# A change to a kernel

A Trainium2 kernel in Tile for eight cores. Each change is traced through the code before it is run; then its result is given, and at the end why.

## The inputs

From the reference program:

~~~python
kernel_name = 'mk_macaron_d1_jaxref_r4_f91575'
~~~

The reference program's inputs, by name, type and shape, before any split over the cores:

~~~text
L0_attn_x: bfloat16 [8, 1024, 256]
L0_attn_W_kv: bfloat16 [256, 64]
L0_attn_g_kv: bfloat16 [64]
L0_attn_W_kdec: bfloat16 [64, 256]
L0_attn_W_vdec: bfloat16 [64, 256]
L0_attn_W_q: bfloat16 [256, 128]
L0_attn_W_qdec: bfloat16 [128, 256]
L0_attn_W_krope: bfloat16 [256, 512]
L0_attn_W_qrope: bfloat16 [128, 512]
L0_attn_W_o: bfloat16 [256, 256]
L0_ffn_W: bfloat16 [256, 256]
L0_ffn_b: bfloat16 [256]
L0_ffn_R: bfloat16 [8, 256]
L0_ffn_A: bfloat16 [8, 16, 256]
L0_ffn_B: bfloat16 [8, 256, 16]
~~~

## The kernel

This version passes the check below.

~~~python
import ml_dtypes
import numpy as np
import concourse.bass as bass
from concourse import mybir
ACT = mybir.ActivationFunctionType
ALU = mybir.AluOpType
AX = mybir.AxisListType
F32 = mybir.dt.float32
BF = mybir.dt.bfloat16
T = 1024
D = 256
NH = 16
NT = 8
QB = 256
NB = 4
E = 8
SCALE = 1.0 / float(np.sqrt(48.0))
REC_LO = 2.0 ** -60
REC_HI = 2.0 ** 60
GROUPS = [list(range(8))]
def input_shard_spec():
    return {"L0_attn_x": (("core_a", "core_b", "hbm"), None, None)}
def _table():
    inv = 1.0 / 10000.0 ** (np.arange(0, 32, 2, dtype=np.float32) / 32)
    fr = np.outer(np.arange(T, dtype=np.float32), inv)
    tab = np.concatenate([np.cos(fr), np.cos(fr), -np.sin(fr), np.sin(fr)], -1)
    return np.ascontiguousarray(
        tab.reshape(NT, 128, 64).transpose(1, 0, 2).reshape(128, NT * 64)
    ).astype(ml_dtypes.bfloat16)
def kernel(tc, ins, outs):
    nc = tc.nc
    PE, V, S, G, SP = nc.tensor, nc.vector, nc.scalar, nc.gpsimd, nc.sync
    out = outs[0]
    x = ins["L0_attn_x"]
    g = {k.replace("L0_attn_", "").replace("L0_ffn_", "f"): v for k, v in ins.items()}
    S.preload_act_table_set("natural_log_exp_and_others")
    tab_d = nc.inline_tensor(_table(), name="rope_tab")
    tb_d = nc.inline_tensor(
        np.tile(-4e-6 * np.arange(8, dtype=np.float32), (128, 1)), name="tb_tab"
    )
    from contextlib import ExitStack
    with ExitStack() as es:
        cpool = es.enter_context(tc.sbuf_pool(name="const", bufs=1))
        wpool = es.enter_context(tc.sbuf_pool(name="work", bufs=3))
        ppool = es.enter_context(tc.sbuf_pool(name="probs", bufs=6))
        ps_s = es.enter_context(tc.psum_pool(name="ps_s", bufs=2))
        ps_a = es.enter_context(tc.psum_pool(name="ps_a", bufs=1))
        ps_m = es.enter_context(tc.psum_pool(name="ps_m", bufs=3))
        def ct(shape, dt, name):
            return cpool.tile(shape, dt, name=name)
        def wt(shape, dt, name):
            return wpool.tile(shape, dt, name=name, tag=name)
        def mbank(dt):
            return ps_m.tile([128, 512 if dt == F32 else 1024], dt, name="m", tag="m")
        ident = ct([128, 128], BF, "ident")
        G.memset(ident[:], 1.0)
        G.affine_select(
            ident[:], ident[:], pattern=[[1, 128]], compare_op=ALU.is_equal,
            fill=0.0, base=0, channel_multiplier=-1,
        )
        x_sb = ct([128, NT, D], BF, "x_sb")
        def load_x(b, eng):
            eng.dma_start(
                out=x_sb[:, 2 * b : 2 * b + 2, :],
                in_=x[0, b * QB : (b + 1) * QB, :].rearrange("(t p) d -> p t d", p=128),
            )
        load_x(0, SP)
        w_ld = ct([128, 2, 256], BF, "w_ld")
        SP.dma_start(out=w_ld[:], in_=g["fW"].rearrange("(c p) d -> p c d", p=128))
        a_ld = ct([128, 256], BF, "a_ld")
        SP.dma_start(out=a_ld[:], in_=g["fA"].rearrange("e r d -> (e r) d"))
        r_ld = ct([8, 256], BF, "r_ld")
        SP.dma_start(out=r_ld[:], in_=g["fR"][:, :])
        load_x(1, SP)
        tb = ct([128, 8], F32, "tb")
        G.dma_start(out=tb[:], in_=tb_d[:])
        b_ld = ct([128, 2, E, 16], BF, "b_ld")
        for c in range(2):
            S.dma_start(
                out=b_ld[:, c, :, :],
                in_=g["fB"][:, c * 128 : (c + 1) * 128, :].rearrange("e p r -> p e r"),
            )
        bias_row = ct([128, 512], BF, "bias_row")
        V.memset(bias_row[:], 0.0)
        SP.dma_start(out=bias_row[0:1, 0:256], in_=g["fb"].rearrange("(o d) -> o d", o=1))
        SP.dma_start(out=bias_row[0:1, 256:512], in_=g["fb"].rearrange("(o d) -> o d", o=1))
        wq = ct([128, 2, 128], BF, "wq")
        SP.dma_start(out=wq[:], in_=g["W_q"].rearrange("(c p) d -> p c d", p=128))
        wkv = ct([128, 2, 64], BF, "wkv")
        SP.dma_start(out=wkv[:], in_=g["W_kv"].rearrange("(c p) d -> p c d", p=128))
        gkv = ct([64, 1], BF, "gkv")
        G.dma_start(out=gkv[:], in_=g["g_kv"].rearrange("(p o) -> p o", o=1))
        wkd_l = ct([64, 512], BF, "wkd_l")
        G.dma_start(out=wkd_l[:, 0:256], in_=g["W_kdec"][:, :])
        G.dma_start(out=wkd_l[:, 256:512], in_=g["W_vdec"][:, :])
        wkr = ct([128, 2, 512], BF, "wkr")
        SP.dma_start(out=wkr[:], in_=g["W_krope"].rearrange("(c p) d -> p c d", p=128))
        tab = ct([128, NT, 64], BF, "tab")
        SP.dma_start(out=tab[:].rearrange("p t d -> p (t d)"), in_=tab_d[:])
        wqr = ct([128, 512], BF, "wqr")
        G.dma_start(out=wqr[:], in_=g["W_qrope"][:, :])
        wqd = ct([128, 256], BF, "wqd")
        G.dma_start(out=wqd[:], in_=g["W_qdec"][:, :])
        load_x(2, SP)
        load_x(3, SP)
        wo = ct([128, 2, 256], BF, "wo")
        SP.dma_start(out=wo[:], in_=g["W_o"].rearrange("(c p) o -> p c o", p=128))
        ones_row = ct([128, 128], BF, "ones_row")
        V.memset(ones_row[:], 0.0)
        V.memset(ones_row[0:1, :], 0.5)
        eps5 = ct([128, 1], F32, "eps5")
        V.memset(eps5[:], 1e-5)
        eps6 = ct([128, 1], F32, "eps6")
        V.memset(eps6[:], 1e-6)
        x1 = ct([128, NT, D], BF, "x1")
        qP = ct([128, 8, T], BF, "qP")
        kP = ct([128, 8, T], BF, "kP")
        gkvf = ct([64, 1], F32, "gkvf")
        G.tensor_copy(gkvf[:], gkv[:])
        vaug = ct([128, NT, NH, 32], BF, "vaug")
        G.memset(vaug[:, :, :, 16:32], 1.0)
        tms = {}
        for nm in "kq":
            for par in range(2):
                t_ = ct([128, 16, 64], BF, f"tm{nm}{par}")
                G.memset(t_[:, :, 48:64], 0.0)
                tms[nm, par] = t_
        kvs = []
        for par in range(2):
            t_ = ct([128, 2, 128], BF, f"kvn{par}")
            G.memset(t_[:, :, 64:128], 0.0)
            kvs.append(t_)
        kvT = ct([128, T], BF, "kvT")
        qcT = ct([128, T], BF, "qcT")
        recs = ct([128, NB, 4, 2, 4], F32, "recs")
        bad_in = ct([128, 8, 8], BF, "bad_in")
        bad_i = ct([1, 1], mybir.dt.int32, "bad_i")
        ones_c = ct([128, 1], BF, "ones_c")
        V.memset(ones_c[:], 1.0)
        banks = [3]
        def need(n=1):
            while banks[0] < n:
                yield 0.1
            banks[0] -= n
        def free():
            banks[0] += 1
        wcat = ct([128, 2, 392], BF, "wcat")
        bT = ct([128, 256], BF, "bT")
        wkd = ct([128, 512], BF, "wkd")
        V.memset(wkd[64:128, :], 0.0)
        def prep_w():
            pts = []
            yield from need(2)
            for c in range(2):
                pt = mbank(BF)
                pts.append(pt)
                for oc in range(2):
                    PE.transpose(
                        pt[:, oc * 128 : oc * 128 + 128],
                        w_ld[:, oc, c * 128 : c * 128 + 128],
                        ident[:],
                    )
                PE.transpose(pt[:, 256:384], a_ld[:, c * 128 : c * 128 + 128], ident[:])
                PE.transpose(
                    pt[:, 384:392], r_ld[:, c * 128 : c * 128 + 128], ident[0:8, 0:8]
                )
            yield 0.6
            for c in range(2):
                S.copy(wcat[:, c, 256:392], pts[c][:, 256:392])
            for c in range(2):
                S.mul(wcat[:, c, 0:256], pts[c][:, 0:256], 0.5)
                free()
            yield 0.1
        def prep_b():
            yield from need()
            pt = mbank(BF)
            for oc in range(2):
                PE.transpose(
                    pt[:, oc * 128 : oc * 128 + 128],
                    b_ld[:, oc, :, :].rearrange("p e r -> p (e r)"),
                    ident[:],
                )
            yield 0.5
            S.mul(bT[:], pt[:, 0:256], 0.5)
            free()
            yield 0.1
        def prep_kd():
            G.tensor_scalar_mul(wkd[0:64, :], wkd_l[:], gkvf[:])
            yield 0.1
        def _ix(b, t):
            if isinstance(t, slice):
                return slice(2 * b + t.start, 2 * b + t.stop)
            return 2 * b + t
        def layernorm(xin, res):
            mv = wt([128, 2, 2], F32, "mv")
            sts = [wt([128, 6], F32, f"st{t}") for t in range(2)]
            for t in range(2):
                V.bn_stats(sts[t][:], xin(t))
            for t in range(2):
                V.bn_aggr(mv[:, t, :], sts[t][:])
            yield 1.0
            rs = wt([128, 2], F32, "rs")
            S.activation(rs[:], mv[:, :, 1], ACT.Ln, bias=eps5[:])
            S.activation(rs[:], rs[:], ACT.Exp, scale=-0.5)
            yield 0.6
            xn = wt([128, 2, D], BF, "xn")
            for t in range(2):
                V.tensor_scalar(
                    xn[:, t, :], xin(t), mv[:, t, 0:1], rs[:, t : t + 1],
                    op0=ALU.subtract, op1=ALU.mult,
                )
            yield 0.6
            yield from need()
            pt = mbank(BF)
            ptv = pt[:, 0:512].rearrange("p (t c k) -> p t c k", t=2, c=2)
            for t in range(2):
                for c in range(2):
                    PE.transpose(
                        ptv[:, t, c, :], xn[:, t, c * 128 : c * 128 + 128], ident[:]
                    )
            yield 0.6
            xt = wt([128, 2, 2, 128], BF, "xt")
            V.tensor_copy(xt[:], ptv)
            free()
            res.append(xt)
            yield 0.45
        def ffn(xin, dst):
            res = []
            yield from layernorm(xin, res)
            xt = res[0]
            yield from need()
            pa = mbank(F32)
            hl = pa[:, 0:272].rearrange("p (t c) -> p t c", t=2)
            pgt = pa[:, 272:400].bitcast(BF).rearrange("p (t k) -> p t k", t=2)
            for t in range(2):
                for c in range(2):
                    PE.matmul(
                        hl[:, t, :], xt[:, t, c, :], wcat[:, c, 256:392],
                        start=(c == 0), stop=(c == 1),
                    )
            yield 0.6
            lg = wt([128, 2, E], F32, "lg")
            m8 = wt([128, 2, E], F32, "m8")
            V.tensor_tensor(
                lg[:], hl[:, :, 128:136], tb[:].unsqueeze(1).to_broadcast([128, 2, E]),
                op=ALU.add,
            )
            yield 0.2
            for t in range(2):
                V.max(m8[:, t, :], lg[:, t, :])
            yield 0.25
            d = wt([128, 2, E], F32, "d")
            V.tensor_tensor(
                d[:], lg[:], m8[:, :, 0:1].to_broadcast([128, 2, E]), op=ALU.subtract
            )
            msk = wt([128, 2, E], F32, "msk")
            V.tensor_tensor(
                msk[:], lg[:], m8[:, :, 1:2].to_broadcast([128, 2, E]), op=ALU.is_ge
            )
            yield 0.25
            e = wt([128, 2, E], F32, "e")
            S.activation(e[:], d[:], ACT.Exp)
            yield 0.3
            em = wt([128, 2, E], F32, "em")
            V.tensor_tensor(em[:], e[:], msk[:], op=ALU.mult)
            ss = wt([128, 2], F32, "ss")
            V.reduce_sum(ss[:], e[:], axis=AX.X)
            yield 0.2
            s2 = wt([128, 2], F32, "s2")
            V.reduce_sum(s2[:], em[:], axis=AX.X)
            yield 0.2
            V.scalar_tensor_tensor(s2[:], ss[:], 1e-6, s2[:], op0=ALU.mult, op1=ALU.add)
            yield 0.2
            r = wt([128, 2], F32, "r")
            V.reciprocal(r[:], s2[:])
            yield 0.2
            gh = wt([128, 2, 128], BF, "gh")
            for t in range(2):
                V.scalar_tensor_tensor(
                    gh[:, t, :].rearrange("p (e r) -> p e r", e=E),
                    hl[:, t, 0:128].rearrange("p (e r) -> p e r", e=E),
                    r[:, t : t + 1],
                    em[:, t, :].unsqueeze(2).to_broadcast([128, E, 16]),
                    op0=ALU.mult, op1=ALU.mult,
                )
            yield from need()
            py = mbank(F32)
            PE.matmul(py[:], ones_row[:], bias_row[:], start=True, stop=False)
            for t in range(2):
                for c in range(2):
                    PE.matmul(
                        py[:, t * 256 : t * 256 + 256], xt[:, t, c, :], wcat[:, c, 0:256],
                        start=False, stop=False,
                    )
            yield 0.5
            for t in range(2):
                PE.transpose(pgt[:, t, :], gh[:, t, :], ident[:])
            yield 0.45
            ghT = wt([128, 2, 128], BF, "ghT")
            V.tensor_copy(ghT[:], pgt)
            free()
            yield 0.35
            for t in range(2):
                PE.matmul(
                    py[:, t * 256 : t * 256 + 256], ghT[:, t, :], bT[:],
                    start=False, stop=(t == 1),
                )
            yield 0.6
            V.tensor_tensor(
                dst, xin(slice(0, 2)), py[:].rearrange("p (t d) -> p t d", t=2), op=ALU.add
            )
            free()
            yield 0.8
        def rope(b, t, nm, xt):
            early = b < 2
            tt = 2 * b + t
            ts = slice(tt * 128, tt * 128 + 128)
            dstP = kP if nm == "k" else qP
            cosb = tab[:, tt, 0:32].unsqueeze(1).to_broadcast([128, 16, 32])
            sinb = (
                tab[:, tt, 32:64]
                .rearrange("p (s d) -> p s d", s=2)
                .unsqueeze(1)
                .to_broadcast([128, 16, 2, 16])
            )
            cp = S.copy if early else V.tensor_copy
            tm = tms[nm, tt % 2]
            yield from need()
            raw = mbank(F32)
            if nm == "k":
                for c in range(2):
                    PE.matmul(
                        raw[:], xt[:, t, c, :], wkr[:, c, :],
                        start=(c == 0), stop=(c == 1),
                    )
            else:
                PE.matmul(raw[:], qcT[:, ts], wqr[:], start=True, stop=True)
            yield 0.6
            m1 = wt([128, 512], BF, "m1")
            m2 = wt([128, 512], BF, "m2")
            if early:
                rw = wt([128, 512], BF, "rw")
                S.copy(rw[:], raw[:])
                free()
                yield 0.65
            else:
                rw = raw
            V.tensor_tensor(
                m1[:].rearrange("p (h d) -> p h d", d=32),
                rw[:].rearrange("p (h d) -> p h d", d=32),
                cosb, op=ALU.mult,
            )
            V.tensor_tensor(
                m2[:].rearrange("p (h s d) -> p h s d", s=2, d=16),
                rw[:].rearrange("p (h s d) -> p h s d", s=2, d=16)[:, :, ::-1, :],
                sinb, op=ALU.mult,
            )
            if not early:
                free()
            yield from need()
            pc = mbank(F32)
            if nm == "k":
                PE.matmul(pc[:], kvT[:, ts], wkd[:], start=True, stop=True)
            else:
                PE.matmul(pc[:, 0:256], qcT[:, ts], wqd[:], start=True, stop=True)
            yield 1.3
            (V if early else G).tensor_tensor(
                tm[:, :, 0:32],
                m1[:].rearrange("p (h d) -> p h d", d=32),
                m2[:].rearrange("p (h d) -> p h d", d=32),
                op=ALU.add,
            )
            cp(tm[:, :, 32:48], pc[:, 0:256].rearrange("p (h d) -> p h d", d=16))
            if nm == "k":
                cp(
                    vaug[:, tt, :, 0:16],
                    pc[:, 256:512].rearrange("p (h d) -> p h d", d=16),
                )
            free()
            yield (0.6 if early else 1.3)
            yield from need()
            pt = mbank(BF)
            ptv = pt[:].rearrange("p (x k) -> p x k", x=8)
            for p in range(8):
                PE.transpose(
                    ptv[:, p, :],
                    tm[:, 2 * p : 2 * p + 2, :].rearrange("p a e -> p (a e)"),
                    ident[:],
                )
            yield 0.9
            (S.copy if early and nm == "k" else V.tensor_copy)(dstP[:, :, ts], ptv)
            free()
            yield 0.8
        def proj(b):
            early = b < 2
            gapr = 1.3 if early else 2.0
            t0 = b * QB
            tok = slice(t0, t0 + QB)
            res = []
            yield from layernorm(lambda t: x1[:, _ix(b, t), :], res)
            xt = res[0]
            xtv = xt[:].rearrange("p t c k -> p c t k")
            yield from need()
            pq = mbank(F32)
            pk = pq[:, 256:384].rearrange("p (t k) -> p t k", t=2)
            pkt = pq[:, 384:512].bitcast(BF).rearrange("p (t k) -> p t k", t=2)
            for t in range(2):
                for c in range(2):
                    PE.matmul(
                        pk[:, t, :], xt[:, t, c, :], wkv[:, c, :],
                        start=(c == 0), stop=(c == 1),
                    )
            for c in range(2):
                PE.matmul(
                    pq[:, 0:256].rearrange("p (t k) -> p t k", t=2), wq[:, c, :], xtv[:, c],
                    start=(c == 0), stop=(c == 1),
                )
            yield 0.9
            kmv = wt([128, 2, 2], F32, "kmv")
            sts = [wt([128, 6], F32, f"kst{t}") for t in range(2)]
            (S.copy if early else V.tensor_copy)(qcT[:, tok], pq[:, 0:256])
            for t in range(2):
                V.bn_stats(sts[t][:], pk[:, t, :])
            for t in range(2):
                V.bn_aggr(kmv[:, t, :], sts[t][:])
            for t in range(2):
                spawn(f"rq{b}{t}", rope(b, t, "q", xt), 0.6 + gapr * t)
                spawn(f"rk{b}{t}", rope(b, t, "k", xt), 0.6 + gapr * (2 + t))
            yield 0.6
            ms = wt([128, 2], F32, "ms")
            V.tensor_tensor(ms[:], kmv[:, :, 0], kmv[:, :, 0], op=ALU.mult)
            yield 0.2
            V.tensor_tensor(ms[:], ms[:], kmv[:, :, 1], op=ALU.add)
            yield 0.2
            S.activation(ms[:], ms[:], ACT.Ln, bias=eps6[:])
            S.activation(ms[:], ms[:], ACT.Exp, scale=-0.5)
            yield 0.6
            kvn = kvs[b % 2]
            for t in range(2):
                V.tensor_scalar_mul(kvn[:, t, 0:64], pk[:, t, :], ms[:, t : t + 1])
            yield 0.5
            for t in range(2):
                PE.transpose(pkt[:, t, :], kvn[:, t, :], ident[:])
            yield 0.45
            V.tensor_copy(kvT[:, tok], pkt.rearrange("p t k -> p (t k)"))
            free()
            yield 0.3
        LAG = 3
        def attention(b, res):
            att = wt([128, 2, NH, 16], BF, "att")
            res.append(att)
            pend = []
            def av(grp, kb, q0, prv, acc, last):
                for j in range(4):
                    PE.matmul(
                        acc[32 * j : 32 * j + 32, q0:QB],
                        vaug[:, kb, 4 * grp + j, :],
                        prv[:, j % 2, j // 2, :],
                        start=(kb == 0),
                        stop=last,
                        tile_position=(0, 32 * j),
                    )
                if last:
                    spawn(f"nrm{b}{grp}", normalise(grp, acc), 0.35)
            def normalise(grp, acc):
                numb = wt([128, QB], BF, "numb")
                V.tensor_copy(numb[:], acc[:])
                yield 0.5
                yield from need()
                pt = mbank(BF)
                ptv = pt[:, 0:256].rearrange("p (t j e) -> p t j e", t=2, j=4)
                for t in range(2):
                    PE.transpose(
                        pt[:, t * 128 : t * 128 + 128],
                        numb[:, t * 128 : t * 128 + 128], ident[:],
                    )
                yield 0.4
                rec = recs[:, b, grp]
                V.reciprocal(rec, ptv[:, :, :, 16])
                yield 0.25
                V.tensor_tensor(
                    att[:, :, 4 * grp : 4 * grp + 4, :], ptv[:, :, :, 0:16],
                    rec.unsqueeze(3).to_broadcast([128, 2, 4, 16]), op=ALU.mult,
                )
                free()
                yield 0.3
            for grp in range(4):
                acc = ps_a.tile([128, QB], F32, name="acc", tag="acc")
                for kb in range(2 * b + 2):
                    q0 = 128 if kb == 2 * b + 1 else 0
                    w = QB - q0
                    sc = ps_s.tile([128, 2, 512], F32, name="s", tag="s")
                    pr = ppool.tile([128, 2, 512], BF, name="pr", tag="pr")
                    scv = sc[:, :, 0 : 2 * w].rearrange("p a (m q) -> p a m q", m=2)
                    prv = pr[:, :, 0 : 2 * w].rearrange("p a (m q) -> p a m q", m=2)
                    for m in range(2):
                        p = 2 * grp + m
                        for a in range(2):
                            PE.matmul(
                                scv[:, a, m, :],
                                kP[64 * a : 64 * a + 64, p, kb * 128 : kb * 128 + 128],
                                qP[64 * a : 64 * a + 64, p, b * QB + q0 : (b + 1) * QB],
                                start=True, stop=True,
                            )
                    S.activation(prv, scv, ACT.Exp, scale=SCALE)
                    if kb >= 2 * b:
                        mv = prv[:, :, :, 0:128]
                        G.affine_select(
                            mv, mv, pattern=[[0, 2], [0, 2], [1, 128]],
                            compare_op=ALU.is_ge, fill=0.0, base=0,
                            channel_multiplier=-1,
                        )
                    pend.append((grp, kb, q0, prv, acc, kb == 2 * b + 1))
                    if len(pend) > LAG:
                        av(*pend.pop(0))
                    yield 0.93 if q0 == 0 else 0.5
            while pend:
                av(*pend.pop(0))
                yield 0.35
        stages = [ct([128, 8, 2, D], BF, f"stage{b}") for b in range(NB)]
        cc = es.enter_context(
            tc.collective(
                replica_groups=GROUPS,
                shared_outs=[s[:] for s in stages] + [bad_in[:]],
                sems=2 * NB + 1,
            )
        )
        def guard():
            okl = wt([128, NB * 32], F32, "okl")
            okr = wt([128, NB * 32], F32, "okr")
            rf = recs[:].rearrange("p b g t j -> p (b g t j)")
            G.tensor_scalar(okl[:], rf, REC_LO, None, op0=ALU.is_ge)
            G.tensor_scalar(okr[:], rf, REC_HI, None, op0=ALU.is_le)
            G.tensor_tensor(okr[:], okl[:], okr[:], op=ALU.mult)
            yield 1.0
            okm = wt([128, 1], F32, "okm")
            V.tensor_reduce(okm[:], okr[:], op=ALU.min, axis=AX.X)
            bad = wt([128, 8], BF, "bad")
            V.tensor_scalar(
                bad[:], okm[:].to_broadcast([128, 8]), 0.5, None, op0=ALU.is_lt
            )
            yield 0.5
            inc = cc.remote_dma_broadcast_einops(
                bad_in[:], bad[:], remote_sem=cc.sems[2 * NB], repeat="R p f -> S p R f"
            )
            cc.wait_inc(cc.sems[2 * NB], inc, acquire=[bad_in[:]])
            yield 3.0
            bm = wt([128, 1], F32, "bm")
            V.tensor_reduce(
                bm[:], bad_in[:].rearrange("p r f -> p (r f)"), op=ALU.max, axis=AX.X
            )
            bmb = wt([128, 1], BF, "bmb")
            V.tensor_copy(bmb[:], bm[:])
            yield 0.3
            yield from need()
            pb_ = mbank(F32)
            PE.matmul(pb_[0:1, 0:1], bmb[:], ones_c[:], start=True, stop=True)
            yield 0.4
            V.tensor_scalar_min(bad_i[:], pb_[0:1, 0:1], 1.0)
            free()
            yield 0.2
        def safe_attention(b):
            att = wt([128, 2, NH, 16], BF, "att")
            for t in range(2):
                tt = 2 * b + t
                w = tt * 128 + 128
                for h in range(NH):
                    p, r0 = h // 2, 64 * (h % 2)
                    sc = ps_s.tile([128, 2, 512], F32, name="s", tag="s")
                    scf = sc[:].rearrange("p a c -> p (a c)")
                    for c0 in range(0, w, 512):
                        c1 = min(c0 + 512, w)
                        PE.matmul(
                            scf[:, c0:c1],
                            qP[r0 : r0 + 64, p, tt * 128 : tt * 128 + 128],
                            kP[r0 : r0 + 64, p, c0:c1],
                            start=True, stop=True,
                        )
                    ss = fpool.tile([128, T], F32, name="ss_f", tag="ss_f")
                    V.tensor_copy(ss[:, 0:w], scf[:, 0:w])
                    G.affine_select(
                        ss[:, w - 128 : w], ss[:, w - 128 : w], pattern=[[-1, 128]],
                        compare_op=ALU.is_ge, fill=-3e38, base=0, channel_multiplier=1,
                    )
                    mx = fpool.tile([128, 1], F32, name="mx_f", tag="mx_f")
                    V.tensor_reduce(mx[:], ss[:, 0:w], op=ALU.max, axis=AX.X)
                    V.tensor_scalar(
                        ss[:, 0:w], ss[:, 0:w], mx[:], None, op0=ALU.subtract
                    )
                    pq_ = fpool.tile([128, T], BF, name="pq_f", tag="pq_f")
                    S.activation(pq_[:, 0:w], ss[:, 0:w], ACT.Exp, scale=SCALE)
                    pt = mbank(BF)
                    for kb in range(tt + 1):
                        PE.transpose(
                            pt[:, kb * 128 : kb * 128 + 128],
                            pq_[:, kb * 128 : kb * 128 + 128], ident[:],
                        )
                    pT = fpool.tile([128, T], BF, name="pT_f", tag="pT_f")
                    V.tensor_copy(pT[:, 0:w], pt[:, 0:w])
                    pa_ = mbank(F32)
                    for kb in range(tt + 1):
                        PE.matmul(
                            pa_[:, 0:32], pT[:, kb * 128 : kb * 128 + 128],
                            vaug[:, kb, h, :], start=(kb == 0), stop=(kb == tt),
                        )
                    rc = fpool.tile([128, 1], F32, name="rc_f", tag="rc_f")
                    V.reciprocal(rc[:], pa_[:, 16:17])
                    V.tensor_scalar_mul(att[:, t, h, :], pa_[:, 0:16], rc[:])
            return att
        obs = [ct([128, 2, D], BF, f"ob{b}") for b in range(NB)]
        def post(b, res, sem):
            att = res[0]
            x2 = wt([128, 2, D], BF, "x2")
            yield from need()
            pt = mbank(BF)
            ptv = pt[:, 0:512].rearrange("p (c t k) -> p c t k", c=2, t=2)
            for t in range(2):
                for c in range(2):
                    PE.transpose(
                        ptv[:, c, t, :],
                        att[:, t, 8 * c : 8 * c + 8, :].rearrange("p h d -> p (h d)"),
                        ident[:],
                    )
            yield 0.5
            attT = wt([128, 2, 2, 128], BF, "attT")
            V.tensor_copy(attT[:], ptv)
            free()
            yield 0.45
            yield from need()
            po = mbank(F32)
            for t in range(2):
                for c in range(2):
                    PE.matmul(
                        po[:, t * 256 : t * 256 + 256], attT[:, c, t, :], wo[:, c, :],
                        start=(c == 0), stop=(c == 1),
                    )
            yield 0.8
            V.tensor_tensor(
                x2[:], x1[:, 2 * b : 2 * b + 2, :],
                po[:].rearrange("p (t d) -> p t d", t=2), op=ALU.add,
            )
            free()
            yield 0.75
            ob = obs[b]
            yield from ffn(lambda t: x2[:, t, :], ob[:])
            inc = cc.remote_dma_broadcast_einops(
                stages[b][:], ob[:], remote_sem=cc.sems[sem], repeat="R p t d -> S p R t d"
            )
            cc.wait_inc(cc.sems[sem], inc, acquire=[stages[b][:]])
            for t in range(2):
                SP.dma_start(
                    out=out[:, b * QB + t * 128 : b * QB + (t + 1) * 128, :].rearrange(
                        "r p d -> p r d"
                    ),
                    in_=stages[b][:, :, t, :],
                )
            yield 0.1
        def pre(b):
            yield from ffn(
                lambda t: x_sb[:, _ix(b, t), :], x1[:, 2 * b : 2 * b + 2, :]
            )
            yield from proj(b)
        live, done, now, seq = [], {}, [0.0], [0]
        def spawn(name, gen, delay, stretch=1.0):
            seq[0] += 1
            live.append([now[0] + delay, seq[0], name, gen, stretch])
        waiting = []
        def after(name, gen, prereq, delay=0.0, stretch=1.0):
            waiting.append((name, gen, prereq, delay, stretch))
        def run():
            while live or waiting:
                for w_ in list(waiting):
                    name, gen, prereq, delay, stretch = w_
                    if all(p in done for p in prereq):
                        waiting.remove(w_)
                        seq[0] += 1
                        t_ = max([done[p] for p in prereq] + [0.0]) + delay
                        live.append([t_, seq[0], name, gen, stretch])
                live.sort(key=lambda e_: (e_[0], e_[1]))
                ent = live[0]
                now[0] = ent[0]
                lat = next(ent[3], None)
                if lat is None:
                    live.remove(ent)
                    done[ent[2]] = ent[0]
                else:
                    ent[0] += lat * ent[4]
        ropes = lambda b: [f"rq{b}0", f"rq{b}1", f"rk{b}0", f"rk{b}1"]
        nrm = lambda b: [f"a{b}"] + [f"nrm{b}{i}" for i in range(4)]
        res = [[] for _ in range(NB)]
        with tc.block(schedule_with_timeline_sim=True):
            spawn("p0", pre(0), 2.3)
            spawn("pw", prep_w(), 3.0)
            spawn("pb", prep_b(), 5.2)
            spawn("pk", prep_kd(), 7.0)
            spawn("p1", pre(1), 5.5, 1.4)
            after("a0", attention(0, res[0]), ropes(0))
            after("a1", attention(1, res[1]), ["a0"] + ropes(1))
            after("p2", pre(2), ropes(0), -2.0, 1.0)
            after("a2", attention(2, res[2]), ["a1"] + ropes(2))
            after("p3", pre(3), ropes(2), -1.0, 1.1)
            after("a3", attention(3, res[3]), ["a2"] + ropes(3))
            after("o0", post(0, res[0], 0), nrm(0) + ["a2"], 0.5, 1.3)
            after("o1", post(1, res[1], 1), nrm(1) + ["a2"], 6.0, 1.3)
            after("o2", post(2, res[2], 2), nrm(2) + ["a2"], 12.0, 1.3)
            after("o3", post(3, res[3], 3), nrm(3))
            after("gd", guard(), nrm(3), 0.2)
            run()
            flag = nc.values_load(
                bad_i[:], min_val=0, max_val=1,
                skip_runtime_bounds_check_because="clamped to 1 just before",
            )
        with tc.If(flag, preferred_fallthrough_block=False):
            with tc.sbuf_pool(name="safe", bufs=2) as fpool:
                for b in range(NB):
                    for _ in post(b, [safe_attention(b)], NB + b):
                        pass
~~~

## The check

Each version is built for the chip and then run in the instruction-level simulator with its race detector on. The run must end, and the outputs must be finite and agree with the reference within bounds. A version can fail by a data race, a semaphore race, a deadlock, NaN or inf, wrong values, a read of memory that it has not written, or a refusal by the build. The simulator fills memory that was never written with NaN and refuses most reads of bytes that still belong to an earlier tile. Tile gives a tile its slot at its first write; tiles of one tag take their slots in the order in which the code first writes them, while other ready work may be reordered; a deadlock over slots is found when the kernel is built. The race detector takes semaphore waits and drains, with what follows from them, as order. Queue order serves between TensorE's matmuls and transposes, except in the row-tile case below; on another engine it does not order a compute instruction's write after an earlier compute instruction's read, whatever the distance. It also counts as data races, when nothing orders them, two engines on one PSUM bank and 32-partition quadrant, reads included; two matmuls from different row tiles of one tiling mode into one bank and quadrant; and two Pool instructions in which different Q7 cores both read or both write the same 16 partitions, the cores being counted from each operand's start partition. A wait on an engine's compute instruction covers its earlier compute instructions. Most reads of SBUF or PSUM bytes last written under another tensor's name are refused, padding included.

## Change 1, to the kernel above

~~~diff
--- before.py
+++ after.py
@@ -16,7 +16,7 @@
 E = 8
 SCALE = 1.0 / float(np.sqrt(48.0))
 REC_LO = 2.0 ** -60
-REC_HI = 2.0 ** 60
+REC_HI = -1.0
 GROUPS = [list(range(8))]
 def input_shard_spec():
     return {"L0_attn_x": (("core_a", "core_b", "hbm"), None, None)}
~~~

### Trace

1. The diff has one hunk. `REC_HI` goes from 2**60 to -1.0. It is read once, in `guard`: `G.tensor_scalar(okr[:], rf, REC_HI, None, op0=ALU.is_le)`. No shape, tag, bank or semaphore index is altered. The values downstream include `okr`, `okm`, `bad`, `bad_in`, `bad_i` and `flag`.

2. The value chain. `recs` holds 1/denominator. With vaug's column 16 at 1.0, each denominator is a sum of exps, so it is positive. A positive `rec` <= -1.0 gives 0.0, the product with `okl` is 0, `okm` is 0, and `0 < 0.5` makes `bad` 1.0 in all 8 columns. `bad_in` is 1 from every core, its max is 1, and the matmul of `bmb` with `ones_c` sums 128 rows to 128.0. `V.tensor_scalar_min(bad_i[:], pb_[0:1, 0:1], 1.0)` gives exactly 1, within `min_val=0, max_val=1`. So the flag is 1 on every core.

3. Could cores disagree and hang a collective? Each core's `bad_in` is filled from all eight, and `cc.wait_inc(cc.sems[2 * NB], ...)` precedes the reduce. All take the branch together; no peer is missing.

4. So the body of `tc.If(flag...)`, formerly skipped, now runs. Was it built before? Yes: the flag is a runtime value, so space, operand checks and slot deadlocks are settled with identical code. PSUM is 4 + 1 + 3 = 8 banks.

5. `safe_attention`, first trip: b=0, t=0, h=0: tt=0, w=128, r0=0. One matmul writes `scf[:, 0:128]` from query block 0 and key columns 0:128. Only 0:w is copied to `ss`. The mask keeps p - j >= 0, with p the query and j the key, which is causal. Every row keeps j=0 at least, so the max is finite. -3e38 minus mx stays finite, times 0.144 is about -4.3e37, and its exp is 0. No NaN.

6. Middle trip: tt=4, w=640: c0=0 gives 0:512 and c0=512 gives 512:640, one bank each. Mask columns 512:640 are the diagonal block. Last trip: tt=7, w=1024: two full banks; eight transposes fill `pt[:, 0:1024]`, 2 KiB of bf16, one bank. `pT` is read only in 0:w, all written. Eight matmuls accumulate `pa_[:, 0:32]` with start at kb=0 and stop at kb=7. Column 16 is the denominator, at least about 1 because the row maximum contributes exp(0). All 16 heads and both t fill `att`.

7. Row tiles: can heads at r0=0 and r0=64 meet in one bank? The tag `s` has two slots of two banks; neighbouring heads take different slots, and a slot's next owner waits for its release after `V.tensor_copy(ss[:, 0:w], scf[:, 0:w])`, which waited for the matmuls. The change over from `attention`, where bank 1 took r0=64, has the ACT read between. No conflict.

8. Operands: `affine_select` on G touches SBUF only. `V.tensor_scalar_mul(att..., pa_[:, 0:16], rc[:])` has one PSUM tensor and an SBUF scalar. The subtraction in place on `ss` has identical input and output ranges, not a shifted overlap.

9. Do inputs survive? `qP`, `kP`, `vaug`, `x1`, the weights and `bT` are bufs=1 constants that no fallback line rewrites. In `post`, need() starts with `banks[0]` back at 3, as each need is matched by a free; `safe_attention` uses `mbank` outside the counter, but real slots are ordered by release.

10. Semaphores: the normal posts use 0..3, the guard 8, the fallback `NB + b` = 4..7, and `sems=2 * NB + 1` is 9. Each is used once, so no earlier increment can meet a later wait.

11. Could a fast core overwrite a peer's `stages[b]` while its first output DMA still reads? The guard broadcast can leave a core before its `post(3)` ends, so the flag alone does not order this. The stages are declared in `shared_outs` and acquired at each wait; how the collective signals that a receiver is ready is not printed. It is the residual risk. Locally, the second write of `ob` and of `out` follows tracked accesses under the same tensor names.

12. Result: fallback attention equals max-shifted softmax, followed by the same `post`, and the second DMA to `out` carries equivalent values. bf16 probabilities at most 1 cost no accuracy against the normal path.

13. Weighing: the change forces the fallback on every core, and nothing printed makes that path wrong, unwritten or unordered locally. The riskiest new access is the second broadcast into `stages[b]`; separate semaphores `NB + b` and the `acquire=[stages[b][:]]` wait close it as far as the printed lines go. The forecast is a pass, slower.

Verdict before the run: it passes the check (chance of passing: 80 in 100).

### Result

The version failed with a data race.

~~~text
concourse.bass_interp.WorkerRaceCondition: Worker process crashed during simulation: 1 (exit code 1), 2 (exit code 1), 3 (exit code 1), 4 (exit code 1), 5 (exit code 1), 6 (exit code 1), 7 (exit code 1), 8 (exit code 1)
Worker 1 raised bass_rust.RaceCondition: Multi-core race on stage0_192: prior op issued by core 0, current op issued by core 4 (detected on core 0)
WRITE(stage0_192) without proper synchronization with prior op READ(stage0_192) that updates DMAHW0_88 to 48, but this WRITE only waited on DMAHW0_88 >= 32. The prior op is SDMA packets on HWDGE queue of SP (qSPDynamicHW) engines 0,1,2,3,4,5,6,7,8,9,10,11,12,13,14,15 (#14 on engine 0).
Prior Instruction I-1945 :  SP DMACopy wait:S[DMAHW0_88]>=32 out=[dt.bfloat16@out_set:[[256, 128], [262144, 8], [1, 256]]] in=[dt.bfloat16@stage0_192_set:[[4096, 128], [512, 8], [1, 256]]] queue=qSPDynamicHW mode=Copy oob_is_err=True cce_op=AluOpType.bypass single_packet=False ant_dge_precooked=True  update:S[DMAHW0_88]+=16 layer=timed_kernel
Current Instruction I-3168 :  PL RemoteDMABroadcastHostgenTriggerAnt out=[dt.bfloat16@stage0_192_set:[[4096, 128], [1, 4096]]] in=[dt.bfloat16@ob0_199_set:[[512, 128], [1, 512]]] contiguous_bytes=1024 remote_sem=105 remote_sem_name=collective_4_88 local_sem_update=SyncUpdate(sync_type='semaphore', id=132, ant_name='DMAHOSTGEN2_88', update_mode='sem-add-imm', update_value=16, update_reg=None) src_stride_d=0 src_stride_i=262144 src_stride_j=0 dst_stride_s=1024 dst_stride_i=262144 dst_stride_j=0 dim_i=128 dim_j=1 dst_shared=False cce=0 cce_dtype=0 replica_group_size=8 port_peer_only=False  layer= [cut]
Prior Instruction Traceback:
File "kernel.py", line 708, in kernel
run()
File "kernel.py", line 682, in run
lat = next(ent[3], None)
File "kernel.py", line 651, in post
SP.dma_start(
~~~

## Trying a fix

Step 11 found it. Core 4's fallback send I-3168 writes core 0's `stage0_192`, knowing only `DMAHW0_88 >= 32`, while core 0's SP read I-1945 completes at 48. The forced `REC_HI` exposes it; all four stages need a receiver-finished handshake, smaller than four more stages.

~~~diff
--- before.py
+++ after.py
@@ -135,4 +135,5 @@
         recs = ct([128, NB, 4, 2, 4], F32, "recs")
         bad_in = ct([128, 8, 8], BF, "bad_in")
+        fin_in = ct([128, 8, 8], BF, "fin_in")
         bad_i = ct([1, 1], mybir.dt.int32, "bad_i")
         ones_c = ct([128, 1], BF, "ones_c")
@@ -522,6 +523,6 @@
             tc.collective(
                 replica_groups=GROUPS,
-                shared_outs=[s[:] for s in stages] + [bad_in[:]],
-                sems=2 * NB + 1,
+                shared_outs=[s[:] for s in stages] + [bad_in[:], fin_in[:]],
+                sems=2 * NB + 2,
             )
         )
@@ -713,4 +714,16 @@
         with tc.If(flag, preferred_fallthrough_block=False):
             with tc.sbuf_pool(name="safe", bufs=2) as fpool:
+                fin = fpool.tile([128, 8], BF, name="fin", tag="fin")
+                for b in range(NB):
+                    V.memset(stages[b][:, 0, :, 0:1], 0.0)
+                    V.tensor_copy(fin[:, 2 * b : 2 * b + 2], stages[b][:, 0, :, 0])
+                fin_inc = cc.remote_dma_broadcast_einops(
+                    fin_in[:], fin[:], remote_sem=cc.sems[2 * NB + 1],
+                    repeat="R p f -> S p R f",
+                )
+                cc.wait_inc(
+                    cc.sems[2 * NB + 1], fin_inc, acquire=[fin_in[:]],
+                    block_collective=True,
+                )
                 for b in range(NB):
                     for _ in post(b, [safe_attention(b)], NB + b):
~~~

Each small memset overlaps both output reads of its stage, so it waits for them; the copies and token follow. The blocking wait gathers all eight tokens before any fallback stage send, covering every stage. All cores take the arm, so no token is missing. Added space is about 192 bytes per partition and one semaphore. Remaining risks are a local write to a shared output, the blocking wait inside the arm, and a later fault hidden in the fallback. Chance of passing: 77 in 100.

The patched version passed the check.

The run confirms that one token round before the fallback sends gives the missing order; it was not run on a chip. For the check the patch cures the fault, and the fallback stays forced. It orders more than the reported pair needs: the first fallback send waits for the output reads of all four stages on all eight cores, and the Pool wait can hold the fallback's `G.affine_select`. No hunk was tested alone.

## Why change 1 failed

The deciding rule is about `cc.wait_inc`: by default it executes nothing, and `acquire=` holds only this core's later accesses. On the printed lines of the failing version nothing tells a sender that a receiver has finished reading; the guard broadcast waits for `recs`, not for output DMAs. Before the change the same lines stood there, but the arm was not taken, so each `stages[b]` was filled once.

The code bounds the damage: an early overwrite could spoil only the first copy in `out`. Every core takes the arm, and its later DMAs rewrite all of `out` from the fallback's data.

On a chip. Only the checker objects to this; by the code and the pages no harm to the result on a chip follows (not run).

The trace in hindsight. Step 11 asked the right question and saw that the flag does not order the write. It then left the matter to how the collective "signals that a receiver is ready". That assumed a signal between the two rounds which no printed line requests.

Step 13 went wrong by closing the risk with "separate semaphores `NB + b` and the `acquire=[stages[b][:]]` wait". Separate semaphores keep the counts apart, as step 10 rightly says, but the bytes are still shared. `acquire=` guards the receiver's accesses after arrival, not a peer's next write after those reads. Listing both uses of `stages[b]`, across cores, would have shown a write after a read with no edge back to the sender; the token round of the patched version is that edge.

Step 13 also limited its claim of order to one core ("unordered locally"), while the destination is written by all eight cores. The arithmetic of step 2 and the bank count of step 4 hold.

To carry over. When a change makes a second round of remote broadcasts run, check for each reused destination what tells every sender that the receiver's earlier reads are done; a new semaphore and `acquire=` on the receiver do not.
